# A change to a kernel

A Trainium2 kernel in raw Bass. Each change is traced through the code before it is run; then its result is given, and at the end why.

## The inputs

From the reference program:

~~~python
kernel_name = 'mk_seq_preln_d1_jaxref_r4_5e5b03'
~~~

The reference program's inputs, by name, type and shape:

~~~text
L0_attn_hidden_states: float32 [2, 2048, 256]
L0_attn_Wq: float32 [256, 256]
L0_attn_bq: float32 [256]
L0_attn_Wk: float32 [256, 256]
L0_attn_bk: float32 [256]
L0_attn_Wv: float32 [256, 256]
L0_attn_bv: float32 [256]
L0_attn_Wo: float32 [768, 256]
L0_attn_bo: float32 [256]
L0_attn_Wg: float32 [256, 3]
L0_attn_bg: float32 [3]
L0_attn_Wc: float32 [1024, 256]
L0_attn_bc: float32 [256]
L0_attn_Ws: float32 [256, 1]
L0_attn_bs: float32 [1]
L0_ffn_ln1_w: float32 [256]
L0_ffn_ln2_w: float32 [256]
L0_ffn_wqkv: float32 [384, 256]
L0_ffn_wo: float32 [256, 256]
L0_ffn_gate_w: float32 [8, 256]
L0_ffn_w13: float32 [8, 1024, 256]
L0_ffn_w2: float32 [8, 256, 512]
~~~

## The kernel

This version passes the check below. Parts that the changes do not touch are left out, as marked.

~~~python
from contextlib import ExitStack
import concourse.bass as bass
import numpy as np
from concourse import mybir
F32 = mybir.dt.float32
BF16 = mybir.dt.bfloat16
I32 = mybir.dt.int32
U32 = mybir.dt.uint32
ALU = mybir.AluOpType
ACT = mybir.ActivationFunctionType
AX = mybir.AxisListType
P = 128
B, L, H = 2, 2048, 256
C = H // P
T = B * L // P
TB = L // P
RATIO = 4
NBLK = L // RATIO
CT = NBLK // P
SEL = 128
WIN = 64
SCALE = 0.25
NH, NKV, HD = 16, 4, 16
GRP = NH // NKV
QKVW = (NH + 2 * NKV) * HD
E = 8
# ... lines 27 to 31 left out
class Chain:
    def __init__(self, eng, sem, base=0):
        self.eng, self.sem, self.base, self.k = eng, sem, base, 0
    def at(self, base):
        self.base, self.k = base, 0
    def link(self, ins, apart=False):
        self.k += 1
        ins.then_inc(self.sem, 1)
        if apart:
            wait_apart(self.eng, self.sem, self.base + self.k)
        else:
            self.eng.wait_ge(self.sem, self.base + self.k)
PASSED = []
def wait_apart(eng, sem, value):
    eng.wait_ge(sem, value)
    eng.sem_inc(PASSED[0], 1)
def build(nc, x, Wq, bq, Wk, bk, Wv, bv, Wo, bo, Wg, bg, Wc, bc, Ws, bs,
          ln1_w, ln2_w, wqkv, wo, gate_w, w13, w2, cos_t, sin_t, out):
    with ExitStack() as whole:
        def sb(name, shape, dt=F32, ctx=whole):
            return ctx.enter_context(nc.sbuf_tensor(name, shape, dt))
        def ps(name, shape, dt=F32, ctx=whole):
            return ctx.enter_context(nc.psum_tensor(name, shape, dt))
        stage_sems = []
        def sem(name):
            stage_sems.append(nc.alloc_semaphore(name=name))
            return stage_sems[-1]
# ... lines 59 to 63 left out
        ident = sb("ident", [P, P])
# ... lines 65 to 68 left out
        with ExitStack() as layer1:
# ... lines 70 to 82 left out
            GS = sb1("GS", [P, T, 4])
# ... lines 84 to 90 left out
    x_rows, x1, base, xnT, ident, ones, GS = v.x_rows, v.x1, v.base, v.xnT, v.ident, v.ones, v.GS
# ... lines 92 to 209 left out
    base, xnT, ident, ones, GS = v.base, v.xnT, v.ident, v.ones, v.GS
# ... lines 211 to 343 left out
            nmax = sb("nmax", [P, 2, 2], F32, c3)
            rs = sb("rs", [P, 2, 2], F32, c3)
            prob = sb("prob", [P, 2, 512], F32, c3)
# ... lines 347 to 522 left out
def stage4(nc, layer, sb, ps, sem, env):
    v = Names(env)
    base, xnT, ident, GS, x1 = v.base, v.xnT, v.ident, v.GS, v.x1
    HALF = WIN // 2
    TOK = TB * WIN + HALF
    CW = TOK // 3
# ... lines 529 to 535 left out
    with ExitStack() as ctx:
# ... lines 537 to 541 left out
        nmax = sb("nmax4", [P, 2, 1], F32, ctx)
# ... lines 543 to 551 left out
        pS = ps("pS4", [P, 2, 512], F32, ctx)
        pPT = ps("pPT4", [P, 512], F32, ctx)
        pO = ps("pO4", [P, 2, 512], F32, ctx)
# ... lines 555 to 558 left out
        with nc.Block() as block:
# ... lines 560 to 571 left out
            def _(pe):
# ... lines 573 to 582 left out
                def tile_scores(t):
# ... lines 584 to 587 left out
                    for w in range(2):
                        at = off + w * HALF
# ... lines 590 to 644 left out
            def _(act):
                def projected(n):
                    b, g, w, m = pieces[n]
                    act.wait_ge(s.qk_mm, n + 1)
                    dst = (kT if w else qT)[:, m, b, g * CW:(g + 1) * CW]
                    if w:
                        nc.scalar.activation(dst, pQK[:, n % 2, 0:CW], ACT.Identity, bias=v.bqk[:, 1, m:m + 1]).then_inc(s.qk_out, 1)
                    else:
                        nc.scalar.activation(dst, pQK[:, n % 2, 0:CW], ACT.Identity, bias=bqs[:, m:m + 1],
                                             scale=SCALE).then_inc(s.qk_out, 1)
# ... lines 655 to 664 left out
                def values(t):
                    act.wait_ge(s.v_mm, t + 1)
                    if t >= 2:
                        act.wait_ge(s.out_mm, t - 1)
                    nc.scalar.copy(V[0:NK, t % 2, :], pV[0:NK, 0:H]).then_inc(s.v_out, 1)
# ... lines 670 to 683 left out
            def _(dve):
                def most(t):
# ... lines 686 to 688 left out
                    nc.vector.tensor_reduce(nmax[:, t % 2, :], pS[:, t % 2, 0:WIN], AX.X, ALU.max,
                                            negate=True).then_inc(s.negmax, 1)
# ... lines 691 to 745 left out
def stages_layer2(nc, whole, sb, ps, sem, env):
    v = Names(env)
    with ExitStack() as late:
# ... lines 749 to 755 left out
        jrow, ej, before, rowf = (sb(n, [P, NTAB], F32, late) for n in ("jrow", "ej", "before", "rowf"))
        cmp = sb("cmp", [P, E, NTAB], F32, late)
        steps = sb("steps", [P, T], F32, late)
        padf, ntile, ends = (sb(n, [P, E], F32, late) for n in ("padf", "ntile", "ends"))
        counts = sb("counts", [P, E], F32, late)
# ... lines 761 to 764 left out
        with ExitStack() as att:
            QKV = sb("QKV", [P, T, QKVW], F32, att)
# ... lines 767 to 776 left out
def stage5(nc, sb, ps, sem, env, base_env):
    v, u = Names(env), base_env
    x1, ident = u.x1, u.ident
# ... lines 780 to 782 left out
    with ExitStack() as ctx:
# ... lines 784 to 813 left out
        def rotate(eng, ns, side, i, k):
# ... lines 815 to 818 left out
            src = qk[:, k, two, :].rearrange("p t (n d) -> p t n d", d=8)
# ... lines 820 to 831 left out
        with nc.Block() as block:
# ... lines 833 to 842 left out
            def _(pe):
                pe.wait_ge(s.raw_in, 48)
                for n in range(6):
                    rows = E if n == 5 else P
# ... lines 847 to 855 left out
                def step(i, k, first=False, last=False):
                    pe.wait_ge(s.h, G * i + G)
                    for g in range(G):
                        for c in range(C):
                            done = nc.tensor.transpose(pT[:, g, c, :], h[:, g, c * P:(c + 1) * P], ident[:, :])
                    done.then_inc(s.hT_mm, 1)
                    pe.wait_ge(s.hT_out, i + 1)
                    for g in range(2):
                        pe.wait_ge(s.v_out, 2 * i + g + 1)
                        pe.wait_ge(s.qk_out, 2 * i + g + 1)
                        for j in range(2 * g, 2 * g + 2):
                            for c in range(C):
                                done = nc.tensor.matmul(pQ[:, j, 0:QKVW], hT[:, j, c, :], wqkvT[:, c, :],
# ... lines 869 to 872 left out
            def _(act):
                act.sem_inc(s.v_out, 2)
                act.sem_inc(s.qk_out, 2)
                def step(i, k, first=False, last=False):
                    act.wait_ge(s.hT_mm, i + 2)
                    act.wait_ge(s.qkv_mm, 2 * i + 2)
                    nc.scalar.copy(hT[:, :, :, :], pT[:, :, :, :]).then_inc(s.hT_out, 1)
                    for g in range(2):
                        act.wait_ge(s.qkv_mm, 2 * i + g + 3)
                        act.wait_ge(turned[g], 2 * i + 2)
                        nc.scalar.copy(qk[:, k, 2 * g:2 * g + 2, :], pQ[:, 2 * g:2 * g + 2, 0:QK]).then_inc(s.qk_out, 1)
                        nc.scalar.copy(v.QKV[:, bass.ds(G * i + 2 * g, 2), QK:QKVW],
# ... lines 885 to 887 left out
            def _(pool):
                pool.sem_inc(turned[0], 4)
# ... lines 890 to 895 left out
                def step(i, k, first=False, last=False):
                    wait_apart(pool, s.square, G * i + G)
                    nc.gpsimd.tensor_scalar(rstd[:, 2, :], sq[:, :], 1.0 / H, 1e-5, ALU.mult, ALU.add).then_inc(s.eps2, 1)
# ... lines 899 to 903 left out
                    if not first:
# ... lines 905 to 909 left out
            def _(dve):
                k = 0
                for n in range(6):
                    for c in range(C):
                        dve.wait_ge(s.wT_mm, k + 1)
                        rows = E if n == 5 else P
                        dst = (wqkvT[:, c, n * P:(n + 1) * P] if n < 3 else v.woT[:, c, (n - 3) * P:(n - 2) * P]
                               if n < 5 else v.gwT[:, c, :])
                        nc.vector.tensor_copy(dst, pT[:, 2 * (k % 2), 0, 0:rows]).then_inc(s.wT_out, 1)
                        k += 1
                dve.wait_ge(s.small_in, 64)
                dve.sem_inc(turned[1], 4)
                def moments(i, first=False):
                    if not first:
# ... lines 924 to 929 left out
                def step(i, k, first=False, last=False):
                    dve.wait_ge(s.rstd1, i + 1)
                    if not first:
                        dve.wait_ge(s.h, G * i)
                    for g in range(G):
                        nc.vector.tensor_scalar(xl[:, g, :], x1[:, G * i + g, :], mv[:, g, 0:1], rstd[:, 1, g:g + 1],
                                                ALU.subtract, ALU.mult).then_inc(s.xl, 1)
                    for g in range(G):
                        dve.wait_ge(s.xl, G * i + g + 1)
                        nc.vector.tensor_tensor_reduce(junk[:, g, :], xl[:, g, :], xl[:, g, :], 1.0, 0.0, ALU.mult, ALU.add,
                                                       sq[:, g:g + 1]).then_inc(s.square, 1)
                    if not last:
                        moments(i + 1)
                    dve.wait_ge(s.rstd2, i + 1)
                    dve.wait_ge(s.hT_mm, i + 1)
                    for g in range(G):
                        nc.vector.scalar_tensor_tensor(out=h[:, g, :], in0=xl[:, g, :], scalar=rstd[:, 3, g:g + 1],
                                                       in1=ln1_b[:, :], op0=ALU.mult, op1=ALU.mult).then_inc(s.h, 1)
                    if not first:
                        rotate(dve, nc.vector, 1, i - 1, 1 - k)
                moments(0, first=True)
                groups(dve, step)
                rotate(dve, nc.vector, 1, NGR - 1, 1)
PARTS_Q = (0, 0, 1, 1, 0, 2)
PARTS_K = (0, 1, 0, 1, 2, 0)
NPART = len(PARTS_Q)
ROWS = NPART * HD
CH = L // 512
def key_order(c):
# ... lines 959 to 1029 stand in the diff
        mask_qk = sb("mask_qk", [P, P], BF16, ctx)
        mask_kq = sb("mask_kq", [P, P], BF16, ctx)
        Qt = sb("Qt", [P, TB, GRP, ROWS], BF16, ctx)
        Kt = sb("Kt", [P, TB, ROWS], BF16, ctx)
        rem = sb("rem", [P, 2, TB, GRP * HD], F32, ctx)
# ... lines 1035 to 1063 stand in the diff
                now = src if part == 0 else rests[part - 1]
                ch.link(ns.tensor_copy(parts(at[0]), now), apart=True)
                for n in at[1:]:
                    ns.tensor_copy(parts(n), parts(at[0])).then_inc(copied, 1)
# ... lines 1068 to 1089 stand in the diff
                nc.gpsimd.memset(VV[:, :, :, :], 0.0).then_inc(s.zero, 1)
                nc.gpsimd.tensor_copy(identb[:, :], ident[:, :]).then_inc(s.masks_b, 1)
                pool.wait_ge(s.zero, 2)
                nc.gpsimd.affine_select(out=maskf[:, :], in_=maskf[:, :], compare_op=ALU.is_ge, fill=NEG, base=0,
                                        pattern=[[-1, P]], channel_multiplier=1).then_inc(s.masks, 1)
                nc.gpsimd.memset(VV[:, :, :, HD:HD + 1], 1.0).then_inc(s.vv_init, 1)
                pool.wait_ge(s.masks, 1)
                nc.gpsimd.tensor_copy(mask_qk[:, :], maskf[:, :]).then_inc(s.masks_b, 1)
                pool.wait_ge(s.masks_b, 2)
                nc.gpsimd.memset(maskf[:, :], 0.0).then_inc(s.zero, 1)
                pool.wait_ge(s.zero, 3)
                nc.gpsimd.affine_select(out=maskf[:, :], in_=maskf[:, :], compare_op=ALU.is_ge, fill=NEG, base=0,
                                        pattern=[[1, P]], channel_multiplier=-1).then_inc(s.masks, 1)
                pool.wait_ge(s.masks, 2)
# ... lines 1104 to 1180 stand in the diff
                        if diag:
                            last = nc.tensor.matmul(pS[:, p % NSC, lo:lo + P], identb[:, :], mask_kq[:, :], start=False,
                                                    stop=True)
# ... lines 1184 to 1291 stand in the diff
                dve.wait_ge(s.qchain, 5)
# ... lines 1293 to 1358 stand in the diff
ID = H + E
NTAB = MAXT + 2
BOTH = 9
def stage7(nc, sb, ps, sem, env, base_env):
    v, u = Names(env), base_env
    x1, ident, QKV = u.x1, u.ident, v.QKV
    G = 4
    NGR = T // G
    with ExitStack() as ctx:
        stats = sb("stats7", [P, G, 6], F32, ctx)
        mv = sb("mv7", [P, G, 2], F32, ctx)
        rstd = sb("rstd7", [P, 4, G], F32, ctx)
        sq = sb("sq7", [P, G], F32, ctx)
        junk = sb("junk7", [P, G, H], F32, ctx)
        xl = sb("xl7", [P, G, H], F32, ctx)
        x2 = sb("x27", [P, 2, G, H], F32, ctx)
        at = sb("at7", [P, 2, G, H], F32, ctx)
        aT = sb("aT7", [P, 2, G, C, P], F32, ctx)
        hs = sb("hs7", [P, G, H], F32, ctx)
# ... lines 1378 to 1393 left out
        with nc.Block() as block:
            @block.gpsimd
            def _(pool):
# ... lines 1397 to 1402 left out
                pool.sem_inc(s.resid, 2)
                def step(i, k, before, behind):
                    wait_apart(pool, s.square, G * i + G)
                    nc.gpsimd.tensor_scalar(rstd[:, 2, :], sq[:, :], 1.0 / H, 1e-5, ALU.mult, ALU.add).then_inc(s.eps2, 1)
# ... lines 1407 to 1411 left out
                    nc.gpsimd.tensor_tensor(x1[:, bass.ds(G * i, G), :], x1[:, bass.ds(G * i, G), :], x2[:, k],
# ... lines 1413 to 1416 left out
            def _(pe):
                pe.sem_inc(s.aT_mm, 1)
                pe.sem_inc(s.proj, 1)
                pe.sem_inc(s.hT_mm, 1)
                pe.sem_inc(s.logits, 1)
                def turn_attended(i, k):
                    pe.wait_ge(s.at_in, i + 1)
                    pe.wait_ge(s.aT_out, i + 1)
                    for g in range(G):
                        for c in range(C):
                            last = nc.tensor.transpose(pA[:, g, c, :], at[:, k, g, c * P:(c + 1) * P], ident[:, :])
# ... lines 1428 to 1436 left out
                def turn_h(i):
                    pe.wait_ge(s.hs_in, i + 1)
                    pe.wait_ge(s.hT_out, i + 1)
                    for g in range(G):
                        for c in range(C):
                            last = nc.tensor.transpose(pH[:, g, c, :], hs[:, g, c * P:(c + 1) * P], ident[:, :])
# ... lines 1443 to 1535 left out
def router(nc, sb, ps, sem, env, base_env):
    v, u = Names(env), base_env
    ident, ones, QKV, lg = u.ident, u.ones, v.QKV, v.lg
# ... lines 1539 to 1543 left out
    with ExitStack() as ctx:
# ... lines 1545 to 1552 left out
        pr = sb("pr", [P, T, E], F32, ctx)
# ... lines 1554 to 1567 left out
        both, place, picked = pr, lg, sums
        topi = sums[:, 1, :, :].bitcast(U32)
        with nc.Block() as block:
# ... lines 1571 to 1643 left out
            def _(dve):
# ... lines 1645 to 1677 left out
                now, d = 0, 1
                while d < T:
# ... lines 1680 to 1683 left out
                    now, d = 1 - now, 2 * d
# ... lines 1685 to 1711 left out
def tables(nc, tc, v, s, counts, iota8, iotap):
    count = counts[:, :]
    tc.link(nc.vector.scalar_tensor_tensor(out=v.padf[:, :], in0=iota8[:, :], scalar=float(CAP), in1=count,
                                           op0=ALU.mult, op1=ALU.add))
# ... lines 1716 to 1731 left out
    tc.link(nc.vector.scalar_tensor_tensor(out=v.rowf[:, :], in0=v.ej[:, :], scalar=float(CAP), in1=v.rowf[:, :],
                                           op0=ALU.mult, op1=ALU.add))
# ... lines 1734 to 1737 left out
def stage8(nc, sb, ps, sem, env, base_env):
    v, u = Names(env), base_env
    ident = u.ident
    with ExitStack() as ctx:
        w13T, w2T = v.w13T, v.w2T
        with ExitStack() as c2:
# ... lines 1744 to 1747 left out
            at = 0
# ... lines 1749 to 1927 left out
def kernel(**inputs):
# ... lines 1929 to 1935 left out
    for name, a in arrays.items():
        args.append(nc.dram_tensor(name, a.shape, mybir.dt.from_np(a.dtype), kind="ExternalInput").ap())
    args.append(nc.dram_tensor("out_0_dram", (B, L, H), F32, kind="ExternalOutput").ap())
# ... lines 1939 to 1941 left out
~~~

## The check

Each version is built for the chip and then run in the instruction-level simulator with its race detector on. The run must end, and the outputs must be finite and agree with the reference within bounds. A version can fail by a data race, a semaphore race, a deadlock, NaN or inf, wrong values, a read of memory that it has not written, or a refusal by the build. The simulator fills memory that was never written with NaN and refuses most reads of bytes that still belong to an earlier tile.

## Change 1, to the kernel above

~~~diff
--- before.py
+++ after.py
@@ -959,71 +959,94 @@
     if c == 0:
         return list(range(4))
     return [kt for n in range(4) for kt in list(range(n * c, n * c + c)) + [4 * c + n]]
+NG = B * NKV
 KSTEPS = [(c, kt) for c in range(CH) for kt in key_order(c)]
-UNITS = [(h, qt, part) for h in range(GRP) for qt in range(TB) for part in range(qt // 4 + 1)]
+STEPS = [(gi, c, kt) for gi in range(NG) for c, kt in KSTEPS]
+BANKS = 4
+NSC = 3
+LEAD = 4
+def first_step(k):
+    return len(KSTEPS) * (k // CH) + KSTEPS.index((k % CH, 0))
 def background():
     items = []
-    for h in range(GRP):
-        units = [("U", n) for n, unit in enumerate(UNITS) if unit[0] == h]
-        first = sum(1 for unit in UNITS if unit[0] == 0 and unit[1] < TB // 2)
-        if h == 0:
-            items += [("K", 0), ("Q", 0, 0)] + units[:first] + [("K", 1), ("Q", 0, 1)]
-            units = units[first:]
-            turns = [("Q", 1, 0), ("Q", 1, 1)]
+    for gi in range(NG):
+        for c in range(CH):
+            if c % 2 == 0:
+                items += [("K", gi, c // 2)] + [("Q", gi, h, c // 2) for h in range(GRP)]
+            items += [("U", gi, h, qt, part) for h in range(GRP) for qt in range(4 * c, 4 * c + 4) for part in range(c + 1)]
+            items.append(("M", CH * gi + c))
+    for k in range(CH * NG - 1):
+        at = items.index(("M", k))
+        items.insert(at + 10, items.pop(at))
+    return items
+def unit_width(qt, part):
+    return min(512, (qt + 1) * P - 512 * part)
+def cost(item):
+    return unit_width(item[3], item[4]) + 110 if item[0] == "U" else 300
+def schedule():
+    items = background()
+    done, total = [], 0
+    for item in items:
+        total += cost(item)
+        done.append(total)
+    ends, now = [], 0
+    for gi, c, kt in STEPS:
+        now += 512 - max(0, kt - 4 * c) * P + 64
+        ends.append(now)
+    through = [done[items.index(("M", k))] for k in range(CH * NG)]
+    points = [(0.0, through[0])]
+    for k in range(1, CH * NG):
+        points.append((float(ends[max(0, first_step(k) - LEAD)]), through[k]))
+    hull = []
+    for x, y in points:
+        while hull and hull[-1][0] == x:
+            hull.pop()
+        while len(hull) >= 2 and (hull[-1][1] - hull[-2][1]) * (x - hull[-2][0]) <= (y - hull[-2][1]) * (hull[-1][0] - hull[-2][0]):
+            hull.pop()
+        hull.append((x, y))
+    before = [x for x, d in zip(items, done) if d <= through[0]]
+    beside, at = [], len(before)
+    for x in ends:
+        upto = at
+        if x >= hull[-1][0]:
+            level = total
         else:
-            turns = [("Q", k, f) for k in range(2, GRP) for f in range(2)] if h == 1 else []
-        every = len(units) // (len(turns) + 1)
-        for n, unit in enumerate(units):
-            if turns and n and n % every == 0:
-                items.append(turns.pop(0))
-            items.append(unit)
-        items += turns
-    return items + [("M", 0), ("M", 1)]
-def interleave():
-    items = background()
-    width = [min(512, P * (UNITS[x[1]][1] + 1) - 512 * UNITS[x[1]][2]) + 64 if x[0] == "U" else 600 for x in items]
-    step = [512 - max(0, kt - 4 * c) * P + 64 for c, kt in KSTEPS]
-    out, at = [], 0
-    for n in range(len(KSTEPS)):
-        share = min(1.0, sum(step[:n + 1]) / (0.98 * sum(step)))
-        upto = at
-        while upto < len(items) and sum(width[:upto + 1]) <= share * sum(width) + 1e-6:
+            level = next(a[1] + (b[1] - a[1]) * (x - a[0]) / (b[0] - a[0]) for a, b in zip(hull, hull[1:]) if x < b[0])
+        while upto < len(items) and done[upto] <= level + 1e-6:
             upto += 1
-        out.append(items[at:upto])
+        beside.append(items[at:upto])
         at = upto
     assert at == len(items)
-    return out
-class Uses:
-    def __init__(self, passes):
-        kq = 2 + 2 * GRP
-        if isinstance(passes, int) and passes == 0:
-            self.t, self.a, self.d = 0, 1, 1
-        else:
-            self.t, self.a, self.d = (kq + 2) + (kq + 2 + CH) * (passes - 1), 1 + kq * passes, 3 + (2 + CH) * (passes - 1)
-    def use(self, by):
-        self.t += 1
-        if by == "a":
-            self.a += 1
-        else:
-            self.d += 1
-class Ring:
-    BANKS = 4
+    return before, beside
+def contexts(s):
+    if s >= 1 and STEPS[s - 1][2] == 0 and s > 1:
+        return [CH * STEPS[s - 2][0] + STEPS[s - 2][1]]
+    return []
+class Plan:
     def __init__(self):
-        self.at, self.last = -1, [None] * self.BANKS
-    def take(self, item):
-        self.at = (self.at + 1) % self.BANKS
-        before, self.last[self.at] = self.last[self.at], item
-        return self.at, before
+        self.before, self.beside = schedule()
+        order = list(self.before)
+        for s in range(len(STEPS)):
+            order += self.beside[s] + [("O", k) for k in contexts(s)]
+        order.append(("O", CH * NG - 1))
+        self.bank, self.clear, self.count = {}, {}, {}
+        counts = {"copied": 0, "mrow_out": 0, "unit_max": 0, "o_put": 0}
+        last = [None] * BANKS
+        for n, item in enumerate(order):
+            by = {"K": "copied", "Q": "copied", "M": "mrow_out", "U": "unit_max", "O": "o_put"}[item[0]]
+            counts[by] += 1
+            self.bank[item], self.clear[item], self.count[item] = n % BANKS, last[n % BANKS], counts[by]
+            last[n % BANKS] = (by, counts[by])
+        self.units_through = {}
+        for k in range(CH * NG):
+            self.units_through[k] = max(self.count[x] for x in order if x[0] == "U" and CH * x[1] + x[3] // 4 == k)
+        self.last_unit = {x: CH * x[1] + x[3] // 4 for x in order
+                          if x[0] == "U" and self.count[x] == self.units_through[CH * x[1] + x[3] // 4]}
 def stage6(nc, sb, ps, sem, env, base_env):
     v, u = Names(env), base_env
     QKV, ident = v.QKV, u.ident
-    NG = B * NKV
-    NU, NS_ = len(UNITS), len(KSTEPS)
-    BESIDE = interleave()
-    EARLY = 2
-    NSC = 3
-    NHS = GRP * NS_
-    HEAD_UNITS = sum(1 for unit in UNITS if unit[0] == 0)
+    plan = Plan()
+    NS_ = len(KSTEPS)
     with ExitStack() as ctx:
         identb = sb("identb", [P, P], BF16, ctx)
         maskf = sb("maskf", [P, P], F32, ctx)
@@ -1035,29 +1058,23 @@
         KT = sb("KT", [P, 2, L], BF16, ctx)
         QT = sb("QT", [P, 2, GRP, L], BF16, ctx)
         VV = sb("VV", [P, 2, TB, 32], F32, ctx)
-        prob = sb("prob6", [P, 3, 2, 2, 512], F32, ctx)
+        prob = sb("prob6", [P, 3, GRP, 512], F32, ctx)
         mx = sb("mx", [P, GRP, TB, CH], F32, ctx)
-        mrem = sb("mrem", [P, 3, TB, GRP], F32, ctx)
+        mneg = sb("mneg", [P, 2, 4, GRP], F32, ctx)
+        mrem = sb("mrem", [P, 2, 4, GRP], F32, ctx)
         mpart = sb("mpart", [P, TB, GRP, 3], BF16, ctx)
         mrow = sb("mrow", [GRP * 3, L], BF16, ctx)
         oS = sb("oS", [P, 512], F32, ctx)
         den = sb("den", [P, 4, GRP], F32, ctx)
         pS = ps("pS6", [P, NSC, 512], F32, ctx)
         pO = ps("pO6", [P, 512], F32, ctx)
-        pM = ps("pM6", [P, Ring.BANKS, 512], F32, ctx)
-        pMb = [pM[:, k, :].bitcast(BF16) for k in range(Ring.BANKS)]
-        names = ("zero", "masks", "masks_b", "kparts", "vparts", "T_mm", "T_out", "TA_out", "unit_mm", "unit_max",
-                 "mparts", "mrow_in", "head_mm", "head_exp", "pv", "o_out", "den_out", "o_put", "vv_init", "ones_in",
-                 "qchain", "mchain", "first_chain", "first_copied")
+        pM = ps("pM6", [P, BANKS, 512], F32, ctx)
+        pMb = [pM[:, k, :].bitcast(BF16) for k in range(BANKS)]
+        names = ("zero", "masks", "masks_b", "kparts", "vparts", "turn_mm", "copied", "unit_mm", "unit_max", "nmax",
+                 "mparts", "m_mm", "mrow_out", "head_mm", "head_exp", "pv", "o_out", "o_mm", "den_out", "o_put",
+                 "vv_init", "ones_in", "qchain", "mchain", "first_chain", "first_copied")
         s = Names({n: sem("c_" + n) for n in names})
-        def group(gi):
-            b, g = gi // NKV, gi % NKV
-            return b * TB, g
-        def bank_free(gi, p):
-            if p >= NSC:
-                return NHS * gi + p + 1
-            before = max(q for q in range(NHS) if q % NSC == p)
-            return NHS * gi + before + 1 - NHS + NSC
+        mrow_in = [sem(f"c_mrow_in{n}") for n in range(2)]
         def split(ns, ch, copied, src, parts, slots, rests):
             for part in range(3):
                 at = [n for n in range(NPART) if slots[n] == part]
@@ -1068,22 +1085,22 @@
                 if part < 2:
                     ch.link(ns.tensor_tensor(rests[part], now, parts(at[0]), ALU.subtract), apart=True)
         def split_queries(ns, ch, copied, t0, g, room):
-            q = QKV[:, bass.ds(t0, TB), bass.ds(g * GRP * HD, GRP * HD)].rearrange("p t (h d) -> p t h d", d=HD)
+            q = QKV[:, t0:t0 + TB, g * GRP * HD:(g + 1) * GRP * HD].rearrange("p t (h d) -> p t h d", d=HD)
             split(ns, ch, copied, q, lambda n: Qt[:, :, :, n * HD:(n + 1) * HD], PARTS_Q,
                   [r.rearrange("p t (h d) -> p t h d", d=HD) for r in room])
         with nc.Block() as block:
             @block.sync
             def _(sp):
-                def send(gi, par, maxima_out):
-                    sp.wait_ge(s.T_out, maxima_out)
+                sp.wait_ge(s.ones_in, 1)
+                for k in range(CH * NG):
+                    par, cols = (k // CH) % 2, slice(512 * (k % CH), 512 * (k % CH) + 512)
+                    sp.wait_ge(s.mrow_out, k + 1)
+                    if k >= 2:
+                        sp.wait_ge(mrow_in[k % 2], 64 * (k // 2))
                     for h in range(GRP):
-                        sp.dma_start(QT[ROWS:ROWS + 3, par, h, :], mrow[3 * h:3 * h + 3, :]).then_inc(s.mrow_in, 16)
-                sp.wait_ge(s.ones_in, 1)
-                send(0, 0, 1 + 2)
-                send(1, 1, 1 + 2 + (2 + CH - 1))
-                for gi in range(2, NG):
-                    send(gi, gi % 2, (2 + CH) * gi + 2)
-                sp.wait_ge(s.mrow_in, 64 * NG)
+                        sp.dma_start(QT[ROWS:ROWS + 3, par, h, cols], mrow[3 * h:3 * h + 3, cols]).then_inc(mrow_in[k % 2], 16)
+                for n in range(2):
+                    sp.wait_ge(mrow_in[n], 32 * CH * NG)
             @block.gpsimd
             def _(pool):
                 nc.gpsimd.memset(maskf[:, :], 0.0).then_inc(s.zero, 1)
@@ -1104,77 +1121,101 @@
                 nc.gpsimd.tensor_copy(mask_kq[:, :], maskf[:, :]).then_inc(s.masks_b, 1)
                 pool.wait_ge(s.vv_init, 1)
                 ch = Chain(pool, s.qchain)
-                def prepare(gi, par, later=False):
-                    t0, g = group(gi)
-                    tiles = bass.ds(t0, TB)
+                mch = Chain(pool, s.mchain)
+                def prepare(gi):
+                    t0, g = gi // NKV * TB, gi % NKV
+                    if gi >= 1:
+                        pool.wait_ge(s.turn_mm, 10 * gi)
                     ch.at(10 * gi)
-                    k = QKV[:, tiles, bass.ds(NH * HD + g * HD, HD)]
+                    k = QKV[:, t0:t0 + TB, NH * HD + g * HD:NH * HD + (g + 1) * HD]
                     split(nc.gpsimd, ch, s.kparts, k, lambda n: Kt[:, :, n * HD:(n + 1) * HD], PARTS_K,
                           [rem[:, r, :, 0:HD] for r in range(2)])
-                    if not (isinstance(gi, int) and gi == 0):
+                    if gi >= 1:
                         split_queries(nc.gpsimd, ch, s.kparts, t0, g, [rem[:, r] for r in range(2)])
                         assert ch.k == 10
-                    if later:
-                        wait_apart(pool, s.pv, NS_ * (gi - 1) + 2)
-                    nc.gpsimd.tensor_copy(VV[:, par, :, 0:HD],
-                                          QKV[:, tiles, bass.ds((NH + NKV) * HD + g * HD, HD)]).then_inc(s.vparts, 1)
-                prepare(0, 0)
-                pool.wait_ge(s.unit_mm, 2 * HEAD_UNITS + 1)
-                prepare(1, 1)
-                for gi in range(2, NG):
-                    pool.wait_ge(s.unit_mm, NU * (gi - 1) + 2 * HEAD_UNITS + 1)
-                    prepare(gi, gi % 2, later=True)
+                def values_in(gi):
+                    t0, g = gi // NKV * TB, gi % NKV
+                    if gi >= 2:
+                        pool.wait_ge(s.pv, NS_ * (gi - 1))
+                    at = (NH + NKV) * HD + g * HD
+                    nc.gpsimd.tensor_copy(VV[:, gi % 2, :, 0:HD], QKV[:, t0:t0 + TB, at:at + HD]).then_inc(s.vparts, 1)
+                def maxima_parts(k):
+                    tiles = slice(4 * (k % CH), 4 * (k % CH) + 4)
+                    pool.wait_ge(s.nmax, k + 1)
+                    if k >= CH:
+                        pool.wait_ge(s.m_mm, k - CH + 1)
+                    m = mneg[:, k % 2]
+                    mch.link(nc.gpsimd.tensor_copy(mpart[:, tiles, :, 0], m))
+                    mch.link(nc.gpsimd.tensor_tensor(mrem[:, 0], m, mpart[:, tiles, :, 0], ALU.subtract))
+                    mch.link(nc.gpsimd.tensor_copy(mpart[:, tiles, :, 1], mrem[:, 0]))
+                    mch.link(nc.gpsimd.tensor_tensor(mrem[:, 1], mrem[:, 0], mpart[:, tiles, :, 1], ALU.subtract))
+                    nc.gpsimd.tensor_copy(mpart[:, tiles, :, 2], mrem[:, 1]).then_inc(s.mparts, 1)
+                prepare(0)
+                values_in(0)
+                for k in range(CH * NG):
+                    maxima_parts(k)
+                    gi = k // CH + 1
+                    if k % CH == 1 and gi < NG:
+                        prepare(gi)
+                    if k % CH == 3 and gi < NG:
+                        values_in(gi)
             @block.tensor
             def _(pe):
                 pe.wait_ge(s.masks_b, 3)
                 pe.wait_ge(s.ones_in, 1)
-                pe.sem_inc(s.pv, 2)
-                def take(ring, item):
-                    bank, before = ring.take(item)
-                    if before is not None:
-                        pe.wait_ge(*before)
-                    return bank
-                def beside(item, gi, par, cnt, ring):
+                def take(item):
+                    if plan.clear[item] is not None:
+                        name, count = plan.clear[item]
+                        pe.wait_ge(s[name], count)
+                    return plan.bank[item]
+                def beside(item):
                     kind = item[0]
-                    if kind in "KQM":
-                        cnt.use("a" if kind in "KQ" else "d")
-                        bank = take(ring, (s.TA_out, cnt.a) if kind in "KQ" else (s.T_out, cnt.d))
+                    bank = take(item)
+                    if kind == "M":
+                        k = item[1]
+                        pe.wait_ge(s.mparts, k + 1)
+                        for j in range(4):
+                            src = mpart[:, 4 * (k % CH) + j, :, :].rearrange("p h a -> p (h a)")
+                            last = nc.tensor.transpose(pMb[bank][0:3 * GRP, j * P:(j + 1) * P], src, identb[:, :])
+                        last.then_inc(s.m_mm, 1)
+                        return
+                    gi = item[1]
+                    if kind in "KQ":
                         f = item[-1]
-                        if kind == "M":
-                            pe.wait_ge(s.mparts, gi + 1)
-                        else:
-                            pe.wait_ge(s.qchain, 10 * gi + (5 if kind == "K" else 10))
-                            pe.wait_ge(s.kparts, 6 * gi + (3 if kind == "K" else 6))
-                        for k in range(8):
-                            t = 8 * f + k
-                            if kind == "K":
-                                src, rows = Kt[:, t, :], ROWS
-                            elif kind == "Q":
-                                src, rows = Qt[:, t, item[1], :], ROWS
-                            else:
-                                src, rows = mpart[:, t, :, :].rearrange("p h a -> p (h a)"), 3 * GRP
-                            last = nc.tensor.transpose(pMb[bank][0:rows, k * P:(k + 1) * P], src, identb[:, :])
-                        last.then_inc(s.T_mm, 1)
+                        if kind == "K" or gi == 0:
+                            pe.wait_ge(s.qchain, 10 * gi + 5)
+                            pe.wait_ge(s.kparts, 6 * gi + 3)
+                        if kind == "Q":
+                            pe.wait_ge(s.qchain, 10 * gi + 10)
+                            pe.wait_ge(s.kparts, 6 * gi + 6)
+                        for j in range(8):
+                            t = 8 * f + j
+                            src = Kt[:, t, :] if kind == "K" else Qt[:, t, item[2], :]
+                            last = nc.tensor.transpose(pMb[bank][0:ROWS, j * P:(j + 1) * P], src, identb[:, :])
+                        last.then_inc(s.turn_mm, 1)
                         return
-                    n = item[1]
-                    h, qt, part = UNITS[n]
-                    bank = take(ring, (s.unit_max, NU * gi + n + 1))
-                    if qt == 0 or (h == 0 and qt == TB // 2):
-                        pe.wait_ge(s.TA_out, cnt.a)
-                    w = min(512, (qt + 1) * P - 512 * part)
+                    _, gi, h, qt, part = item
+                    par = gi % 2
+                    if part == 0 and qt % 8 == 0:
+                        pe.wait_ge(s.copied, plan.count[("Q", gi, h, qt // 8)])
+                    w = unit_width(qt, part)
                     last = nc.tensor.matmul(pM[:, bank, 0:w], QT[0:ROWS, par, h, qt * P:(qt + 1) * P],
                                             KT[0:ROWS, par, 512 * part:512 * part + w], start=True, stop=part < qt // 4)
                     if part == qt // 4:
                         last = nc.tensor.matmul(pM[:, bank, w - P:w], identb[:, :], mask_qk[:, :], start=False, stop=True)
                     last.then_inc(s.unit_mm, 1)
-                def pair(gi, par, n, pr, between):
-                    c, kt = KSTEPS[n]
+                def pair(n, pr, between):
+                    gi, c, kt = STEPS[n]
+                    par = gi % 2
                     lo = max(0, kt - 4 * c) * P
+                    diag = kt >= 4 * c
+                    if kt == 0 and pr == 0:
+                        pe.wait_ge(mrow_in[c % 2], 64 * ((CH * gi + c) // 2) + 64)
                     for hh in range(2):
                         h = 2 * pr + hh
                         p = GRP * n + h
-                        pe.wait_ge(s.head_exp, bank_free(gi, p))
-                        diag = kt >= 4 * c
+                        if p >= NSC:
+                            pe.wait_ge(s.head_exp, p - NSC + 1)
                         last = nc.tensor.matmul(pS[:, p % NSC, lo:512], KT[0:ROWS + 3, par, kt * P:(kt + 1) * P],
                                                 QT[0:ROWS + 3, par, h, 512 * c + lo:512 * c + 512], start=True,
                                                 stop=not diag)
@@ -1184,108 +1225,88 @@
                         last.then_inc(s.head_mm, 1)
                         if hh == 0:
                             between()
-                def values(gi, par, n):
-                    c, kt = KSTEPS[n]
+                def values(n):
+                    gi, c, kt = STEPS[n]
                     lo = max(0, kt - 4 * c) * P
-                    pe.wait_ge(s.head_exp, NHS * gi + GRP * n + GRP + NSC)
+                    pe.wait_ge(s.head_exp, GRP * n + GRP)
                     if kt == 0:
-                        pe.wait_ge(s.o_out, CH * gi + c + 1)
-                    if n == 0:
+                        if n:
+                            pe.wait_ge(s.o_out, CH * gi + c)
                         pe.wait_ge(s.vparts, gi + 1)
                     for h in range(GRP):
-                        last = nc.tensor.matmul(pO[32 * h:32 * h + 32, lo:512], VV[:, par, kt, :],
-                                                prob[:, n % 3, h // 2, h % 2, lo:512], start=(kt == 0),
+                        last = nc.tensor.matmul(pO[32 * h:32 * h + 32, lo:512], VV[:, gi % 2, kt, :],
+                                                prob[:, n % 3, h, lo:512], start=(kt == 0),
                                                 stop=(kt == 4 * c + 3), tile_position=(0, 32 * h))
                     last.then_inc(s.pv, 1)
-                def chunk_out(gi, c, cnt, ring):
-                    pe.wait_ge(s.o_out, CH * gi + c + 2)
-                    cnt.use("d")
-                    bank = take(ring, (s.T_out, cnt.d))
-                    for k in range(4):
-                        last = nc.tensor.transpose(pM[:, bank, k * P:(k + 1) * P], oS[:, k * P:(k + 1) * P], ident[:, :])
-                    last.then_inc(s.T_mm, 1)
-                def one(gi, par, more):
-                    cnt, ring = Uses(gi + 1), Ring()
-                    pe.wait_ge(s.T_out, cnt.d)
-                    for x in BESIDE[0][:EARLY] if more else []:
-                        beside(x, gi + 1, 1 - par, cnt, ring)
-                    pe.wait_ge(s.mrow_in, 64 * gi + 64)
-                    pair(gi, par, 0, 0, lambda: None)
-                    pair(gi, par, 0, 1, lambda: None)
-                    for n in range(NS_):
-                        extra = BESIDE[n][0 if n else EARLY:] if more else []
-                        def some(place):
-                            for x in extra[place * len(extra) // 5:(place + 1) * len(extra) // 5]:
-                                beside(x, gi + 1, 1 - par, cnt, ring)
-                        some(0)
-                        if n + 1 < NS_:
-                            pair(gi, par, n + 1, 0, lambda: some(1))
-                        else:
-                            some(1)
-                        some(2)
-                        if n:
-                            values(gi, par, n - 1)
-                        some(3)
-                        if n + 1 < NS_:
-                            pair(gi, par, n + 1, 1, lambda: some(4))
-                        else:
-                            some(4)
-                        if n > 1 and KSTEPS[n - 1][1] == 0:
-                            chunk_out(gi, KSTEPS[n][0] - 1, cnt, ring)
-                    values(gi, par, NS_ - 1)
-                    chunk_out(gi, CH - 1, cnt, ring)
-                cnt, ring = Uses(0), Ring()
-                for item in background():
-                    beside(item, 0, 0, cnt, ring)
-                for gi in range(NG):
-                    one(gi, gi % 2, gi + 1 < NG)
+                def chunk_out(k):
+                    pe.wait_ge(s.o_out, k + 1)
+                    bank = take(("O", k))
+                    for j in range(4):
+                        last = nc.tensor.transpose(pM[:, bank, j * P:(j + 1) * P], oS[:, j * P:(j + 1) * P], ident[:, :])
+                    last.then_inc(s.o_mm, 1)
+                for item in plan.before:
+                    beside(item)
+                pair(0, 0, lambda: None)
+                pair(0, 1, lambda: None)
+                last_step = len(STEPS) - 1
+                for n in range(len(STEPS)):
+                    extra = plan.beside[n]
+                    def some(place):
+                        for x in extra[place * len(extra) // 5:(place + 1) * len(extra) // 5]:
+                            beside(x)
+                    some(0)
+                    if n < last_step:
+                        pair(n + 1, 0, lambda: some(1))
+                    else:
+                        some(1)
+                    some(2)
+                    if n:
+                        values(n - 1)
+                    some(3)
+                    if n < last_step:
+                        pair(n + 1, 1, lambda: some(4))
+                    else:
+                        some(4)
+                    for k in contexts(n):
+                        chunk_out(k)
+                values(last_step)
+                chunk_out(CH * NG - 1)
             @block.scalar
             def _(act):
-                act.sem_inc(s.head_exp, NSC)
-                act.sem_inc(s.TA_out, 1)
                 act.wait_ge(s.vv_init, 1)
-                def beside(item, par, cnt, ring):
-                    bank, _before = ring.take(item)
-                    if item[0] == "U":
-                        return
-                    cnt.use("a" if item[0] in "KQ" else "d")
+                def beside(item):
+                    bank = plan.bank[item]
+                    if item[0] in "KQ":
+                        par = item[1] % 2
+                        act.wait_ge(s.turn_mm, plan.count[item])
+                        cols = slice(item[-1] * 1024, item[-1] * 1024 + 1024)
+                        dst = KT[0:ROWS, par, cols] if item[0] == "K" else QT[0:ROWS, par, item[2], cols]
+                        nc.scalar.copy(dst, pMb[bank][0:ROWS, :]).then_inc(s.copied, 1)
                     if item[0] == "M":
-                        return
-                    act.wait_ge(s.T_mm, cnt.t)
-                    cols = slice(item[-1] * 1024, item[-1] * 1024 + 1024)
-                    dst = KT[0:ROWS, par, cols] if item[0] == "K" else QT[0:ROWS, par, item[1], cols]
-                    nc.scalar.copy(dst, pMb[bank][0:ROWS, :]).then_inc(s.TA_out, 1)
-                def one(gi, par, more):
-                    cnt, ring = Uses(gi + 1), Ring()
-                    for x in BESIDE[0][:EARLY] if more else []:
-                        beside(x, 1 - par, cnt, ring)
-                    for n in range(NS_):
-                        c, kt = KSTEPS[n]
-                        lo = max(0, kt - 4 * c) * P
-                        act.wait_ge(s.pv, NS_ * gi + 2 + max(0, n - 2))
-                        for h in range(GRP):
-                            p = GRP * n + h
-                            act.wait_ge(s.head_mm, NHS * gi + p + 1)
-                            nc.scalar.activation(prob[:, n % 3, h // 2, h % 2, lo:512], pS[:, p % NSC, lo:512], ACT.Exp,
-                                                 scale=SCALE).then_inc(s.head_exp, 1)
-                        for x in BESIDE[n][0 if n else EARLY:] if more else []:
-                            beside(x, 1 - par, cnt, ring)
-                        if n > 1 and KSTEPS[n - 1][1] == 0:
-                            cnt.use("d")
-                            ring.take("context")
-                cnt, ring = Uses(0), Ring()
-                for item in background():
-                    beside(item, 0, cnt, ring)
-                for gi in range(NG):
-                    one(gi, gi % 2, gi + 1 < NG)
+                        k = item[1]
+                        act.wait_ge(s.m_mm, k + 1)
+                        if k >= CH:
+                            act.wait_ge(mrow_in[k % 2], 64 * ((k - CH) // 2) + 64)
+                        cols = slice(512 * (k % CH), 512 * (k % CH) + 512)
+                        nc.scalar.copy(mrow[:, cols], pMb[bank][0:3 * GRP, 0:512]).then_inc(s.mrow_out, 1)
+                for item in plan.before:
+                    beside(item)
+                for n, (gi, c, kt) in enumerate(STEPS):
+                    lo = max(0, kt - 4 * c) * P
+                    if n >= 3:
+                        act.wait_ge(s.pv, n - 2)
+                    for h in range(GRP):
+                        p = GRP * n + h
+                        act.wait_ge(s.head_mm, p + 1)
+                        nc.scalar.activation(prob[:, n % 3, h, lo:512], pS[:, p % NSC, lo:512], ACT.Exp,
+                                             scale=SCALE).then_inc(s.head_exp, 1)
+                    for x in plan.beside[n]:
+                        beside(x)
             @block.vector
             def _(dve):
-                dve.sem_inc(s.T_out, 1)
-                dve.sem_inc(s.o_out, 1)
                 nc.vector.memset(KT[ROWS:ROWS + 3, :, :], 1.0).then_inc(s.ones_in, 1)
-                ch = Chain(dve, s.mchain)
                 first = Chain(dve, s.first_chain)
-                spare = prob[:, 0:2, :, :, :].rearrange("p r a b n -> p r (a b n)")
+                spare = prob[:, 0:2, :, :].rearrange("p r a n -> p r (a n)")
                 split_queries(nc.vector, first, s.first_copied, 0, 0,
                               [spare[:, r, 0:TB * GRP * HD].rearrange("p (t n) -> p t n", t=TB) for r in range(2)])
                 dve.wait_ge(s.first_copied, 3)
@@ -1293,66 +1314,49 @@
                 dve.wait_ge(s.kparts, 3)
                 dve.sem_inc(s.qchain, 5)
                 dve.sem_inc(s.kparts, 3)
-                ch.link(nc.vector.memset(mx[:, :, :, :], -3e38))
-                def beside(item, gi, par, cnt, ring):
-                    kind = item[0]
-                    bank, _before = ring.take(item)
-                    if kind in "KQM":
-                        f = item[-1]
-                        if kind == "M" and f == 0:
-                            dve.wait_ge(s.unit_max, NU * gi + NU)
-                            ch.at(6 * gi + 1)
-                            ch.link(nc.vector.reduce_max(mrem[:, 1].rearrange("p t h -> p h t"), mx[:, :, :, :], AX.X))
-                            ch.link(nc.vector.tensor_scalar(mrem[:, 0], mrem[:, 1], -1.0, None, ALU.mult))
-                            ch.link(nc.vector.tensor_copy(mpart[:, :, :, 0], mrem[:, 0]))
-                            ch.link(nc.vector.tensor_tensor(mrem[:, 1], mrem[:, 0], mpart[:, :, :, 0], ALU.subtract))
-                            ch.link(nc.vector.tensor_copy(mpart[:, :, :, 1], mrem[:, 1]))
-                            ch.link(nc.vector.tensor_tensor(mrem[:, 2], mrem[:, 1], mpart[:, :, :, 1], ALU.subtract))
-                            nc.vector.tensor_copy(mpart[:, :, :, 2], mrem[:, 2]).then_inc(s.mparts, 1)
-                        cnt.use("a" if kind in "KQ" else "d")
-                        if kind in "KQ":
-                            return
-                        dve.wait_ge(s.T_mm, cnt.t)
-                        if f == 0 and not (isinstance(gi, int) and gi == 0):
-                            dve.wait_ge(s.mrow_in, 64 * gi)
-                        nc.vector.tensor_copy(mrow[:, f * 1024:f * 1024 + 1024], pMb[bank][0:3 * GRP, :]).then_inc(s.T_out, 1)
+                def beside(item):
+                    if item[0] != "U":
                         return
-                    n = item[1]
-                    h, qt, part = UNITS[n]
-                    dve.wait_ge(s.unit_mm, NU * gi + n + 1)
-                    w = min(512, (qt + 1) * P - 512 * part)
-                    nc.vector.reduce_max(mx[:, h, qt, part:part + 1], pM[:, bank, 0:w], AX.X).then_inc(s.unit_max, 1)
-                def chunk(gi, c, cnt, after):
-                    dve.wait_ge(s.pv, NS_ * gi + after + 2)
+                    _, gi, h, qt, part = item
+                    dve.wait_ge(s.unit_mm, plan.count[item])
+                    nc.vector.reduce_max(mx[:, h, qt, part:part + 1], pM[:, plan.bank[item], 0:unit_width(qt, part)],
+                                         AX.X).then_inc(s.unit_max, 1)
+                    if item in plan.last_unit:
+                        k = plan.last_unit[item]
+                        c = k % CH
+                        dve.wait_ge(s.unit_max, plan.count[item])
+                        if k >= 2:
+                            dve.wait_ge(s.mparts, k - 1)
+                        nc.vector.tensor_reduce(mneg[:, k % 2].rearrange("p t h -> p h t"),
+                                                mx[:, :, 4 * c:4 * c + 4, 0:c + 1], AX.X, ALU.max,
+                                                negate=True).then_inc(s.nmax, 1)
+                def chunk(k, n):
+                    dve.wait_ge(s.pv, n)
+                    if k:
+                        dve.wait_ge(s.o_mm, k)
                     nc.vector.tensor_copy(oS[:, :], pO[:, :]).then_inc(s.o_out, 1)
-                def chunk_put(gi, c, cnt, ring):
-                    t0, g = group(gi)
-                    cnt.use("d")
-                    bank, _before = ring.take("context")
-                    dve.wait_ge(s.T_mm, cnt.t)
-                    o = pM[:, bank, :].rearrange("p (k h d) -> p k h d", k=4, h=GRP)
+                def chunk_put(k):
+                    gi, c = k // CH, k % CH
+                    t0, g = gi // NKV * TB, gi % NKV
+                    dve.wait_ge(s.o_mm, k + 1)
+                    o = pM[:, plan.bank[("O", k)], :].rearrange("p (k h d) -> p k h d", k=4, h=GRP)
                     nc.vector.reciprocal(den[:, :, :], o[:, :, :, HD]).then_inc(s.den_out, 1)
-                    dve.wait_ge(s.den_out, CH * gi + c + 1)
+                    dve.wait_ge(s.den_out, k + 1)
                     nc.vector.tensor_tensor(
-                        QKV[:, bass.ds(t0 + 4 * c, 4), bass.ds(g * GRP * HD, GRP * HD)].rearrange("p k (h d) -> p k h d", d=HD),
+                        QKV[:, t0 + 4 * c:t0 + 4 * c + 4, g * GRP * HD:(g + 1) * GRP * HD].rearrange("p k (h d) -> p k h d", d=HD),
                         o[:, :, :, 0:HD], den[:, :, :].unsqueeze(3).to_broadcast([P, 4, GRP, HD]),
-                        ALU.mult).then_inc(s.T_out, 1)
-                def one(gi, par, more):
-                    cnt, ring = Uses(gi + 1), Ring()
-                    for n in range(NS_):
-                        for x in BESIDE[n] if more else []:
-                            beside(x, gi + 1, 1 - par, cnt, ring)
-                        if n > 1 and KSTEPS[n - 1][1] == 0:
-                            chunk_put(gi, KSTEPS[n][0] - 1, cnt, ring)
-                        if n and KSTEPS[n][1] == 0:
-                            chunk(gi, KSTEPS[n - 1][0], cnt, n)
-                    chunk(gi, CH - 1, cnt, NS_)
-                    chunk_put(gi, CH - 1, cnt, ring)
-                cnt, ring = Uses(0), Ring()
-                for item in background():
-                    beside(item, 0, 0, cnt, ring)
-                for gi in range(NG):
-                    one(gi, gi % 2, gi + 1 < NG)
+                        ALU.mult).then_inc(s.o_put, 1)
+                for item in plan.before:
+                    beside(item)
+                for n, (gi, c, kt) in enumerate(STEPS):
+                    for x in plan.beside[n]:
+                        beside(x)
+                    for k in contexts(n):
+                        chunk_put(k)
+                    if n and kt == 0:
+                        chunk(CH * gi + c - 1, n)
+                chunk(CH * NG - 1, len(STEPS))
+                chunk_put(CH * NG - 1)
 CAP = B * L + P
 MAXT = 2 * B * L // P + E
 REC = H + 16
~~~

### Trace

1. The hunks, in order.
 - Scheduling: `UNITS`, `interleave`, `Uses` and `Ring` go. `STEPS` (320 steps over 8 groups), `background`, `schedule`, `contexts` and `Plan` come. They fix the pM bank, clearing semaphore and count of each item.
 - Tiles and semaphores: `prob6` is reshaped. `mneg` is new, `mrem` shrinks, and `turn_mm, copied, nmax, m_mm, mrow_out, o_mm` and two `mrow_in` are added.
 - SP: row sends go per 512-column chunk.
 - Pool: `prepare`, `values_in` and `maxima_parts`, the last moved from DVE.
 - PE, ACT, DVE: one flat loop over `STEPS`. The initial `sem_inc` calls on `pv`, `head_exp`, `o_out`, `T_out` and `TA_out` are dropped, and so is the `mx` memset.

2. Space. `prob6` keeps 3·4·512 floats. `mneg` adds 128 bytes and `mrem` falls from 768 to 128. PSUM is pS 3 + pO 1 + pM 4 = 8 banks, as before.

3. Item order. A group has 16, 32, 48 and 64 units, with five K/Q items ahead of chunks 0 and 2. `items.insert(at + 10, items.pop(at))` puts M(k) ten items later for k = 0..30. Every chunk has at least 16 units, so the M items stay ascending. `before` ends at M(0). At the end `level = total`, so `assert at == len(items)` holds.

4. Does M(k) precede its scores on PE? The hull pops points below the chord, so it lies on or above each (ends[first_step(k)-4], through[k]). M(k) is therefore in `beside` no later than iteration first_step(k)-4, and `pair(first_step(k))` is issued in iteration first_step(k)-1. For k=1, M(1) is in iteration 0 and pair(4) in iteration 3.

5. How far ahead does the background run? A group costs 91432 against 19968 of step time. After point k=3 the hull is nearly straight, slope 4.58. through[4]-through[3] is 13748-3458 = 10290, about 2250 time units, so M(4gi) falls near step 40(gi-1)+24, and group gi's first K item just before step 40(gi-1)+20. All steps of group gi-2 are issued by iteration 40(gi-1).

6. Can `values_in(gi)` stall the pool for ever? It waits `pv >= 40(gi-1)` before `maxima_parts(4gi)`. PE would block on M(4gi) only near step 40(gi-1)+24, after values(40(gi-1)-1). For gi=2 that is pv 40 against M(8) near step 64. No cycle. VV[par] is also free then.

7. `prepare(gi)` comes after `maxima_parts(4(gi-1)+1)` and waits `turn_mm >= 10*gi`. The second-half K/Q transposes of gi-1 come before M of that chunk on PE and need only earlier data. The pool proceeds, and Kt and Qt are free. Chain counts: a split links 5, K plus Q give 10, and kparts 3+3 per group. For gi=0, DVE's `sem_inc(s.qchain, 5)` supplies the second half, before turn_mm can reach 10.

8. Ring. `take` waits for the previous user of the bank. `Plan` orders `beside[s]` then `("O", k)`, the order PE issues them. Counts per kind agree with the increments: K/Q `copied`, M `mrow_out`, U `unit_max`, O `o_put`. Each is on the last reader of the bank, so no bank conflict arises. `s[name]` subscripts `Names`, whose body is left out.

9. Maxima. Is `mx` read unwritten without the memset? The reduce takes `mx[:, :, 4 * c:4 * c + 4, 0:c + 1]`, and units fill parts 0..c for exactly those tiles. DVE waits for its own `unit_max` count first. `mneg[k%2]` is rewritten after `mparts >= k-1`, which means maxima_parts(0..k-2) are done. For k=2 that is 1. `mpart` is rewritten after `m_mm >= k-3`.

10. `mrem[:, 1]`: the last copy of maxima_parts(k) reads it with no pool wait, and maxima_parts(k+1) writes it. In between, the pool waits on the first link of k+1. The Trainium skill's GPSIMD page has each core working through its share in sequence and an instruction complete only when all eight are done, so that link's completion implies the earlier copy's.

11. Rows to QT. Each k sends 4·16 = 64 on `mrow_in[k%2]`. SP waits 64·(k//2) before reusing the parity, so no later DMA can fill an earlier count. PE waits 64·(k//2)+64. For k=5 that is 192, the third send on sem 1. ACT waits for k-4's send before rewriting those mrow columns. The final value is 1024 = 64·16. The QT rows written for group gi were last read by group gi-2's scores, ahead of M on PE; TensorE matmuls complete in program order per the skill's TensorE page, and `m_mm`, `mrow_out` carry that to SP.

12. KT/QT rows 0..95. Units with `part == 0 and qt % 8 == 0` wait for that head's Q copy; K is copied before it. Scores come after these units on PE. ACT's overwrite for gi follows transposes issued after group gi-2.

13. Scores and values. pS: `head_exp >= p-2` means exp p-3 is done. prob: `pv >= n-2` means values(n-3) is done. values(n) waits for 4n+4 exps. All agree with zero starts. The DVE's use of `spare` ends before qchain reaches 10, so before any exp.

14. Context. At n=4, DVE waits pv 4 and copies pO; PE values(4) waits o_out 1; chunk_out(0) in iteration 5 waits o_out 1; chunk_put(0) waits o_mm 1. For k=1 at n=12, chunk waits o_mm 1 before rewriting oS. The last: pv 320, o_out 32, o_mm 32. The QKV columns overwritten are this group's Q, read before `qchain` allowed its transposes.

15. Cross-engine cycle? ACT iteration n needs head_mm of step n (issued in PE iteration n-1) and values(n-3) (iteration n-2). PE iteration n needs ACT's exps of n and its `beside[n]` copies. DVE's chunk at n needs values(n-1), issued in PE iteration n, and PE needs that chunk only for values(n) in n+1. No loop closes.

16. Weighing: the riskiest new access is the row DMA into QT two groups later, closed by `sp.wait_ge(s.mrow_out, k + 1)` behind `m_mm`; next is the pool's pv wait, closed by the schedule arithmetic. What remains open is the unprinted `Names`. The forecast is that this version passes.

Verdict before the run: it passes the check (chance of passing: 85 in 100).

### Result

The version passed the check. It also gave the right result on a Trainium2 chip.

## Why change 1 passed

A near version failed with a semaphore race:

~~~text
SemaphoreRace: PE (I-6610) waits for semaphore $139 c_mrow_in >= 320, which can be met by SP (I-4326) (incremented it to 272), SP (I-4327) (incremented it to 288), SP (I-4328) (incremented it to 304), SP (I-4329) (incremented it to 320) and also by SP (I-4331) (incremented it to 336), SP (I-4332) (incremented it to 352), SP (I-4333) (incremented it to 368), SP (I-4334) (incremented it to 384): on hardware the wait may pass after either.
~~~

From that version to this one:

~~~diff
--- before.py
+++ after.py
@@ -1072,7 +1072,8 @@
         pMb = [pM[:, k, :].bitcast(BF16) for k in range(BANKS)]
         names = ("zero", "masks", "masks_b", "kparts", "vparts", "turn_mm", "copied", "unit_mm", "unit_max", "nmax",
-                 "mparts", "m_mm", "mrow_out", "mrow_in", "head_mm", "head_exp", "pv", "o_out", "o_mm", "den_out", "o_put",
+                 "mparts", "m_mm", "mrow_out", "head_mm", "head_exp", "pv", "o_out", "o_mm", "den_out", "o_put",
                  "vv_init", "ones_in", "qchain", "mchain", "first_chain", "first_copied")
         s = Names({n: sem("c_" + n) for n in names})
+        mrow_in = [sem(f"c_mrow_in{n}") for n in range(2)]
         def split(ns, ch, copied, src, parts, slots, rests):
             for part in range(3):
@@ -1095,7 +1096,10 @@
                     par, cols = (k // CH) % 2, slice(512 * (k % CH), 512 * (k % CH) + 512)
                     sp.wait_ge(s.mrow_out, k + 1)
+                    if k >= 2:
+                        sp.wait_ge(mrow_in[k % 2], 64 * (k // 2))
                     for h in range(GRP):
-                        sp.dma_start(QT[ROWS:ROWS + 3, par, h, cols], mrow[3 * h:3 * h + 3, cols]).then_inc(s.mrow_in, 16)
-                sp.wait_ge(s.mrow_in, 64 * CH * NG)
+                        sp.dma_start(QT[ROWS:ROWS + 3, par, h, cols], mrow[3 * h:3 * h + 3, cols]).then_inc(mrow_in[k % 2], 16)
+                for n in range(2):
+                    sp.wait_ge(mrow_in[n], 32 * CH * NG)
             @block.gpsimd
             def _(pool):
@@ -1207,5 +1211,5 @@
                     diag = kt >= 4 * c
                     if kt == 0 and pr == 0:
-                        pe.wait_ge(s.mrow_in, 64 * (CH * gi + c) + 64)
+                        pe.wait_ge(mrow_in[c % 2], 64 * ((CH * gi + c) // 2) + 64)
                     for hh in range(2):
                         h = 2 * pr + hh
@@ -1283,5 +1287,5 @@
                         act.wait_ge(s.m_mm, k + 1)
                         if k >= CH:
-                            act.wait_ge(s.mrow_in, 64 * (k - CH) + 64)
+                            act.wait_ge(mrow_in[k % 2], 64 * ((k - CH) // 2) + 64)
                         cols = slice(512 * (k % CH), 512 * (k % CH) + 512)
                         nc.scalar.copy(mrow[:, cols], pMb[bank][0:3 * GRP, 0:512]).then_inc(s.mrow_out, 1)
~~~

The easiest break was the row DMA count. For each chunk k, SP sends four DMAs of 16, 64 in all, and PE and ACT wait for chunk k's rows while chunk k+1's may be in flight.

The near version put every send on `s.mrow_in`, and SP waited only for `mrow_out` between chunks. Its PE wait `64 * (CH * gi + c) + 64` is 320 at k=4. The message says that I-4326 to I-4329 (to 320) or I-4331 to I-4334 (to 384) can meet it. The counts make these, likely, the sends of k=4 and k=5.

The rule, from the message and the Trainium skill's DMA page: DMAs in flight together on one semaphore can fill each other's count, so a threshold that leaves some of them uncounted does not say whose data landed. Here the score matmuls could read QT rows not yet written (not run on a chip).

This version alternates `mrow_in[k % 2]`, and `sp.wait_ge(mrow_in[k % 2], 64 * (k // 2))` holds send k until send k-2 has fully landed. Each semaphore then has one send outstanding. PE's wait for k=4 becomes 192 on semaphore 0, met only by sends 0, 2 and 4. ACT's wait before rewriting `mrow` uses the same parity: at k=5 it is 64 on semaphore 1, send 1.

The trace in hindsight. The forecast was right, and step 11 decided it: "SP waits 64·(k//2) before reusing the parity" is the line the near version lacked. Its 192 for k=5 and final 1024 recount correctly.

Step 15 is false once and also incomplete. "PE needs that chunk only for values(n)": `chunk_out` also waits `o_out` k+1 in iteration n+1, as step 14 says. "PE iteration n needs ACT's exps of n" falls short: head 3 of `pair(n + 1, 1)` waits `head_exp` 4n+5, so it also needs exp 4n+4, the first of step n+1. No loop closes, since `some(4)` is issued before that head.

Step 8 left open `s[name]` on `Names`, whose body is left out; the pass settles that.

To carry over. When DMA sends are split into smaller pieces that can overlap, check for each wait on a semaphore that every send it does not count is ordered after that wait or after the full count of the sends it counts, as when the issuing engine waits for the previous send's full count. Then recount each waiter's threshold for that semaphore alone.
